# A change to a kernel

A Trainium2 kernel in raw Bass. Each change is traced through the code before it is run; then its result is given, and at the end why.

## The inputs

From the reference program:

~~~python
kernel_name = 'mk_metaformer_d1_conv_nchw256_0f2dba'
_drawn_inputs = setup_inputs
def setup_inputs(seed: int = 0):
    np.random.seed(seed)
    _w = jnp.asarray
    def _rec_inputs():
        import jax
        import jax.numpy as jnp
        _gk = jax.random.key(seed)
        x = -0.0009896 + 1 * jax.random.normal(jax.random.fold_in(_gk, 1), (2, 256, 56, 56), jnp.float32)
        return x
    x = _rec_inputs()
    def _L0_conv_setup():
        import jax, jax.numpy as jnp
        import numpy as np
        K = 7
        NH = 8
        def _window_start(L, k):
            i = jnp.arange(L)
            return jnp.clip(i - k // 2, 0, L - k)
        key = jax.random.key(seed)
        ks = jax.random.split(key, 5)
        B, C, H, W = (2, 256, 56, 56)
        return {'x': jax.random.normal(ks[0], (B, C, H, W), dtype=jnp.float32), 'w_qkv': jax.random.normal(ks[1], (3 * C, C), dtype=jnp.float32) * 0.02, 'b_qkv': jnp.zeros((3 * C,), dtype=jnp.float32), 'rpb': jax.random.normal(ks[2], (NH, 2 * K - 1, 2 * K - 1), dtype=jnp.float32) * 0.02, 'w_proj': jax.random.normal(ks[3], (C, C), dtype=jnp.float32) * 0.02, 'b_proj': jnp.zeros((C,), dtype=jnp.float32)}
    _L0_conv_all = _L0_conv_setup()
    _L0_conv_in = {k: v for k, v in _L0_conv_all.items() if k in ('w_qkv', 'b_qkv', 'rpb', 'w_proj', 'b_proj', )}
    del _L0_conv_all
    def _L0_ffn_setup():
        import jax, jax.numpy as jnp
        import numpy as np
        TOP_K = 2
        key = jax.random.key(seed)
        ks = jax.random.split(key, 4)
        B, L, D, H, E = (8, 4096, 256, 1024, 8)
        s = 0.02
        return {'x': jax.random.normal(ks[0], (B, L, D), jnp.float32), 'Wg': jax.random.normal(ks[1], (D, E), jnp.float32) * s, 'bg': jnp.zeros((E,), jnp.float32), 'W1': jax.random.normal(ks[2], (E, D, H), jnp.float32) * s, 'b1': jnp.zeros((E, H), jnp.float32), 'W2': jax.random.normal(ks[3], (E, H, D), jnp.float32) * s, 'b2': jnp.zeros((E, D), jnp.float32)}
    _L0_ffn_all = _L0_ffn_setup()
    _L0_ffn_in = {k: v for k, v in _L0_ffn_all.items() if k in ('Wg', 'bg', 'W1', 'b1', 'W2', 'b2', )}
    del _L0_ffn_all
    return {
        "x": x,
        "L0_conv_w_qkv": _L0_conv_in["w_qkv"],
        "L0_conv_b_qkv": _L0_conv_in["b_qkv"],
        "L0_conv_rpb": _L0_conv_in["rpb"],
        "L0_conv_w_proj": _L0_conv_in["w_proj"],
        "L0_conv_b_proj": _L0_conv_in["b_proj"],
        "L0_ffn_Wg": _L0_ffn_in["Wg"],
        "L0_ffn_bg": _L0_ffn_in["bg"],
        "L0_ffn_W1": _L0_ffn_in["W1"],
        "L0_ffn_b1": _L0_ffn_in["b1"],
        "L0_ffn_W2": _L0_ffn_in["W2"],
        "L0_ffn_b2": _L0_ffn_in["b2"],
    }
def setup_inputs(seed=0):
    import zlib
    import numpy as np
    out = dict(_drawn_inputs(seed))
    spreads = {'L0_conv_b_qkv': (0.0, 0.1),
     'L0_conv_b_proj': (0.0, 0.1),
     'L0_ffn_bg': (0.0, 0.1),
     'L0_ffn_b1': (0.0, 0.307),
     'L0_ffn_b2': (0.0, 0.1)}
    factors = {'L0_conv_w_qkv': 3.096, 'L0_conv_rpb': 28.237}
    for name, (base, spread) in spreads.items():
        noise = np.random.default_rng([zlib.crc32(name.encode()), seed]).standard_normal(out[name].shape)
        drawn = base * np.exp(spread * noise) if base else spread * noise
        out[name] = jnp.asarray(drawn.astype(out[name].dtype))
    for name, factor in factors.items():
        out[name] = (out[name] * factor).astype(out[name].dtype)
    return out
~~~

## The kernel

This version passes the check below. Parts that the changes do not touch are left out, as marked.

~~~python
import math
import concourse.bass as bass
from concourse import mybir
from contextlib import ExitStack
F32 = mybir.dt.float32
F16 = mybir.dt.float16
BF16 = mybir.dt.bfloat16
I32 = mybir.dt.int32
U32 = mybir.dt.uint32
ALU = mybir.AluOpType
ACT = mybir.ActivationFunctionType
AX = mybir.AxisListType
B, C, H, W = 2, 256, 56, 56
# ... lines 14 to 19 left out
QT = 112
# ... lines 21 to 24 left out
KEYS = KR * KCOL
BANDS = H // QR
COLS = W // QC
BAND = QR * W
# ... lines 29 to 38 left out
E, FH = 8, 1024
HC = FH // 128
ST = 256
CHOICES = 2 * TOKENS
HT = ST // 2
NT = ((CHOICES + E * (HT - 1)) // HT + 1) // 2
# ... lines 45 to 54 left out
WSCALE = 64.0
EW = KC * FH
# ... lines 57 to 62 left out
def attention_tiles(nc, c):
    def sb(name, shape, dt):
        return c.enter_context(nc.sbuf_tensor("h_" + name, shape, dt))
    def sem(name):
        return c.enter_context(nc.semaphore("h_" + name))
# ... lines 68 to 108 left out
def stage_a(nc, x, wqkv, bqk, brow, rpb, w1, ident, rpb_pad, rpb_cols, qk_hi, qk_lo, v_rows, bias, w1s, ht, q_mask, k_mask,
            ident16, bproj, op):
    with ExitStack() as c:
        def sb(name, shape, dt):
            return c.enter_context(nc.sbuf_tensor(name, shape, dt))
        def sem(name):
            return c.enter_context(nc.semaphore(name))
# ... lines 116 to 138 left out
        ps_q = c.enter_context(nc.psum_tensor("a_ps_q", [128, 4, 512], F32))
# ... lines 140 to 152 left out
        hi_ok = sem("a_hi_ok")
# ... lines 154 to 179 left out
        with nc.Block() as block:
            @block.sync
            def _(sp):
# ... lines 183 to 188 left out
                def step(s, tok, e, more):
# ... lines 190 to 196 left out
                    sp.dma_start(qk_hi[:, :, bass.ds(tok, BAND)], o_hi[:, s]).then_inc(stored_hi[s], 16)
                    sp.dma_start(qk_lo[:, :, bass.ds(tok, BAND)], o_lo[:, s]).then_inc(stored_lo[s], 16)
# ... lines 199 to 203 left out
                sp.dma_start(b_f[:, :], brow.to_broadcast([128, 2 * C])).then_inc(b_in, 16)
# ... lines 205 to 209 left out
                sp.dma_start(op["b_f"][:, :], bproj.to_broadcast([128, C])).then_inc(op["b_ld"], 16)
# ... lines 211 to 232 left out
            def _(dve):
# ... lines 234 to 258 left out
                def low_half(s):
                    dve.wait_ge(hi_ok, 1)
                    dve.sem_inc(hi_ok, -1)
                    dve.tensor_tensor(xt_lo[:, s], ps_t[:, :, 0:BAND], xt_hi[:, s], ALU.subtract).then_inc(xt_ok, 1)
                def step(s, ahead, last):
# ... lines 264 to 282 left out
                    for b in range(2):
                        dve.wait_ge(vh_ok, b + 1)
                        dve.tensor_tensor(v_part(s, b, 1), v_sum(b), v_part(s, b, 0), ALU.subtract).then_inc(vl_ok, 1)
# ... lines 286 to 308 left out
                dve.tensor_scalar(w_f[:, :, 0:C], w_f[:, :, 0:C], HD ** -0.5, None, ALU.mult).then_inc(scaled, 1)
# ... lines 310 to 313 left out
                dve.tensor_tensor(w_lo[:, :, :], w_f[:, :, :], w_hi[:, :, :], ALU.subtract).then_inc(w_ok, 1)
# ... lines 315 to 321 left out
                def projection_bias(n):
# ... lines 323 to 333 left out
                    if n < 2:
                        dve.tensor_tensor(b_f[:, :], b_f[:, :], b_part[:, :], ALU.subtract).then_inc(done, 1)
# ... lines 336 to 343 left out
            def _(act):
# ... lines 345 to 351 left out
                def high_half(s):
                    act.wait_ge(t_ok, 1)
                    act.sem_inc(t_ok, -1)
                    act.copy(xt_hi[:, s], ps_t[:, :, 0:BAND]).then_inc(hi_ok, 1)
# ... lines 356 to 359 left out
                def w1_scaled(s):
                    act.activation(w1_in[:, s], w1_in[:, s], ACT.Copy, scale=WSCALE).then_inc(w1_hi, 1)
# ... lines 362 to 401 left out
            def _(pool):
                def split_w1(s, e):
                    pool.wait_ge(w1_hi, 1)
                    pool.sem_inc(w1_hi, -1)
                    pool.tensor_tensor(w1_part(1, e, s), w1_in[:, s], w1_part(0, e, s), ALU.subtract).then_inc(w1_free, 1)
# ... lines 407 to 447 left out
            def _(pe):
# ... lines 449 to 458 left out
                def step(s, last):
                    pe.wait_ge(xt_ok, 1)
                    pe.sem_inc(xt_ok, -1)
                    for m in range(4):
                        if m < 2:
                            pe.matmul(ps_q[:, m, 0:BAND], b_rows[:, m * 128:(m + 1) * 128], even[:, :], start=True, stop=False)
                        for n in range(3 * KC):
                            (w, xx), k = parts[n % 3], n // 3
                            mm = pe.matmul(ps_q[:, m, 0:BAND], w[:, k, m * 128:(m + 1) * 128], xx[:, s, k, :],
                                           start=n == 0 and m >= 2, stop=n == 3 * KC - 1)
                        mm.then_inc(q_ok, 1)
# ... lines 470 to 473 left out
                    for t in range(TPG):
                        out = ps_v[0:QT, t // 2, (t % 2) * C:(t % 2 + 1) * C]
                        pe.matmul(out, even[:, 0:QT], b_rows[:, C:2 * C], start=True, stop=False)
                        for n in range(3 * KC):
                            (w, xx), k = parts[n % 3], n // 3
                            mm = pe.matmul(out, xx[:, s, k, t * QT:(t + 1) * QT], w[:, k, 2 * C:3 * C],
                                           start=False, stop=n == 3 * KC - 1)
                        if t % 2:
                            mm.then_inc(v_ok, 1)
# ... lines 483 to 490 left out
def projection_rows(nc, c):
    def sb(name, shape, dt):
        return c.enter_context(nc.sbuf_tensor("p_" + name, shape, dt))
    return {
# ... lines 495 to 499 left out
        "b_ld": c.enter_context(nc.semaphore("p_b_ld")), "b_step": c.enter_context(nc.semaphore("p_b_step")),
    }
def opening(nc, c):
    def sb(name, shape, dt):
        return c.enter_context(nc.sbuf_tensor("o_" + name, shape, dt, side="right"))
    def sem(name):
        return c.enter_context(nc.semaphore("o_" + name))
# ... lines 507 to 525 left out
def stage_b(nc, qk_hi, qk_lo, v_rows, bias, q_mask, k_mask, ident16, attn, x, wproj, wg, bg, ident, consts, tri,
            tok_no, tile_consts, op, ht):
    with ExitStack() as c:
        def sb(name, shape, dt):
            return c.enter_context(nc.sbuf_tensor(name, shape, dt))
        def sem(name):
            return c.enter_context(nc.semaphore(name))
# ... lines 533 to 544 left out
        ps_s = c.enter_context(nc.psum_tensor("b_ps_s", [128, 4, 512], F32))
# ... lines 546 to 552 left out
        hi_ok = sem("b_hi_ok")
# ... lines 554 to 581 left out
        with nc.Block() as block:
            @block.sync
            def _(sp):
# ... lines 585 to 618 left out
                sp.dma_start(op["b_g"][:, :], bg.to_broadcast([128, E])).then_inc(op["k_in"], 16)
# ... lines 620 to 636 left out
            def _(pe):
# ... lines 638 to 641 left out
                def scores(j, opens):
# ... lines 643 to 648 left out
                    for u in range(2):
                        hp = 2 * (j % SPT) + u
                        for rows, q, k in ((128, q_st1, k_st1), (96, q_st2, k_st2)):
                            mm = pe.matmul(ps_s[:, j % 4, u * KEYS:(u + 1) * KEYS],
# ... lines 653 to 656 left out
                    mm.then_inc(s_ok, 1)
# ... lines 658 to 711 left out
            def _(dve):
# ... lines 713 to 724 left out
                def pair(off, first, last):
# ... lines 726 to 729 left out
                    def cast(j):
                        used[p_ok] += 2
                        dve.wait_ge(p_ok, used[p_ok])
                        dve.tensor_copy(p16[:, j % RING, 0:K2], s_sb[:, j % RING, :]).then_inc(hi_ok, 1)
# ... lines 734 to 738 left out
                    def normalise(n):
# ... lines 740 to 742 left out
                        for h in range(2):
                            lanes = slice(h * TQ, (h + 1) * TQ)
                            done = dve.tensor_tensor(
# ... lines 746 to 749 left out
                    def release(ends):
                        take(scaled)
                        dve.sem_inc(o_end if ends else o_out, 1)
# ... lines 753 to 822 left out
            def _(pool):
                pool.memset(p16[:, :, 2 * K2:2 * K2 + 32], 0.0).then_inc(clear, 1)
                def pair(first, last):
                    used = 0
                    for k in range(STEPS + (CAST_LAG if last else 0)):
                        j = earlier(k, CAST_LAG, first)
                        if j is not None and j < STEPS and j % 2:
                            used += 2
                            pool.wait_ge(hi_ok, used)
                            for m in (j - 1, j):
                                pool.tensor_tensor(p16[:, m % RING, K2:2 * K2], s_sb[:, m % RING, :], p16[:, m % RING, 0:K2],
                                                   ALU.subtract).then_inc(lo_ok, 1)
                    pool.sem_inc(hi_ok, -used)
# ... lines 836 to 839 left out
def stage_c(nc, x, attn, w2, b1, b2, ident16, x1_out, slots_dram, spare, carry, w2s, keep, op):
    with ExitStack() as c:
        def sb(name, shape, dt):
            return c.enter_context(nc.sbuf_tensor(name, shape, dt))
        def sem(name):
            return c.enter_context(nc.semaphore(name))
# ... lines 846 to 867 left out
        first = sb("c_first", [1, E + 1], F32)
# ... lines 869 to 873 left out
        expert_f = sb("c_expert_f", [1, NT], F32)
        ps_a = c.enter_context(nc.psum_tensor("c_ps_a", [128, KC, 512], F32))
        ps_p = c.enter_context(nc.psum_tensor("c_ps_p", [128, 2, 512], F32))
        ps_x = c.enter_context(nc.psum_tensor("c_ps_x", [128, KC, 512], F32))
        ps_g = c.enter_context(nc.psum_tensor("c_ps_g", [128, 512], F32))
        ps_r = c.enter_context(nc.psum_tensor("c_ps_r", [128, 512], F32))
# ... lines 880 to 884 left out
        tile_no = tc[0:1, E + 1:E + 1 + NT]
        full_at = tc[0:1, E + 1 + NT:E + 1 + NT + MAXT]
# ... lines 887 to 901 left out
        hi_ok = sem("c_hi_ok")
        lo_ok = sem("c_lo_ok")
        g_ok = sem("c_g_ok")
# ... lines 905 to 921 left out
        def w2_part(n, p):
            e, s = p // 2, p % 2
            return w2s[:, e, n, s * WCH:(s + 1) * WCH]
        parts = [[] if i < 2 else [i - 2] if i < 10 else [2 * i - 12, 2 * i - 11] for i in range(STEPS_C)]
        with nc.Block() as block:
            @block.sync
            def _(sp):
# ... lines 929 to 941 left out
                for i in range(STEPS_C):
# ... lines 943 to 953 left out
                    if i == 1:
                        sp.dma_start(keep["id"][:, :], ident16).then_inc(keep_in, 16)
                        sp.dma_start(keep["b1"][:, :], b1).then_inc(keep_in, 16)
                        sp.dma_start(keep["b2"][:, :, :].rearrange("p e c -> p (e c)"), b2.to_broadcast([128, E * C])
                                     ).then_inc(keep_in, 16)
                        sp.dma_start(x1_out[TOKENS:TOKENS + ST, :], x[0:ST, :]).then_inc(spare_in, 16)
                    if 2 <= i < 2 + SPARE // ST:
                        n = E * CAP + (i - 2) * ST
                        sp.dma_start(slots_dram[n:n + ST, :], spare).then_inc(spare_in, 16)
                sp.wait_ge(pad_ok, 1)
                for e in range(E // 2):
                    row = sp.value_load(pad_no[0:1, e:e + 1], min_val=0, max_val=ROWS - ST)
                    sp.dma_start(slots_dram[bass.ds(row, ST), :], spare).then_inc(pad_in, 16)
# ... lines 967 to 969 left out
                sp.wait_ge(spare_in, 16 * (SPARE // ST + 1))
                sp.wait_ge(pad_in, 16 * E)
            @block.tensor
            def _(pe):
                def turn(dst, src, n, done):
                    for k in range(KC):
                        for g in range(n):
                            last = pe.transpose(dst[:, k, g * 128:(g + 1) * 128], src[:, g, k * 128:(k + 1) * 128], id_c[:, :])
                    last.then_inc(done, 1)
                def turn_attention(i):
# ... lines 980 to 982 left out
                    turn(ps_a, a_sb[:, i % 2], groups(i), a_tr)
# ... lines 984 to 993 left out
                def turn_xn(i):
# ... lines 995 to 997 left out
                    turn(ps_x, xn[:, i % 2], groups(i), x_tr)
# ... lines 999 to 1010 left out
                def gate_logits(i):
# ... lines 1012 to 1018 left out
                    last.then_inc(g_ok, 1)
# ... lines 1020 to 1037 left out
            def _(act):
# ... lines 1039 to 1054 left out
                def high_half(i):
# ... lines 1056 to 1059 left out
                    act.copy(xs16[:, i % XS_RING, 0:n, 0:C], xn[:, i % 2, 0:n]).then_inc(hi_ok, 1)
# ... lines 1061 to 1064 left out
                def high_w2(p):
                    act.wait_ge(w2_ld[p % 2], 16 * (p // 2 + 1))
                    act.activation(w2_part(0, p), w_in[:, p % 2], ACT.Copy, scale=WSCALE).then_inc(w2_hi, 1)
# ... lines 1068 to 1080 left out
                for e in range(E // 2, E):
                    row = act.value_load(pad_no[0:1, e:e + 1], min_val=0, max_val=ROWS - ST)
                    act.dma_start(slots_dram[bass.ds(row, ST), :], spare).then_inc(pad_in, 16)
            @block.gpsimd
            def _(pool):
                def send(i):
# ... lines 1087 to 1089 left out
                    for b in range(2 * groups(i)):
                        pool.indirect_dma_start(out=slots_dram, out_offset=bass.IndirectOffsetOnAxis(
# ... lines 1092 to 1097 left out
            def _(dve):
# ... lines 1099 to 1103 left out
                def residual(i):
# ... lines 1105 to 1110 left out
                    if n == GPS:
                        dve.tensor_tensor(x1[:, s].rearrange("p (b g) c -> p b (g c)", b=2), ps_p[:, :, :],
                                          x_sb[:, s].rearrange("p (b g) c -> p b (g c)", b=2), ALU.add).then_inc(add_ok, 1)
                    else:
                        dve.tensor_tensor(x1[:, s, 0:n, :].rearrange("p g c -> p (g c)"), ps_p[:, 0, 0:n * C],
                                          x_sb[:, s, 0:n, :].rearrange("p g c -> p (g c)"), ALU.add).then_inc(add_ok, 1)
# ... lines 1117 to 1123 left out
                def scales(i):
# ... lines 1125 to 1127 left out
                    dve.scalar_tensor_tensor(shift[:, s, 0:n], st2[:, s, 0:n, 0], -1.0, rs[:, s, 0:n], ALU.mult, ALU.mult
                                             ).then_inc(ab_ok, 1)
                def choose(i):
# ... lines 1131 to 1134 left out
                    dve.wait_ge(g_ok, i + 1)
# ... lines 1136 to 1140 left out
                    link(dve.tensor_tensor(lg, ps_g[:, 0:n * E].rearrange("p (g e) -> p g e", g=n),
                                           b_g[:, :].rearrange("p (a e) -> p a e", a=1).to_broadcast([128, n, E]), ALU.add))
# ... lines 1143 to 1148 left out
                    dve.tensor_tensor(hot[:, s, 0:2 * n, :].rearrange("p (g k) e -> p g k e", k=2),
                                      iota.rearrange("p (a b e) -> p a b e", a=1, b=1).to_broadcast([128, n, 2, E]),
                                      top_i[:, 0:n, 0:2].rearrange("p g (k a) -> p g k a", a=1).to_broadcast([128, n, 2, E]),
                                      ALU.is_equal).then_inc(hot_ok, 1)
                def place(i):
                    r, s, n = i % XS_RING, i % 2, 2 * groups(i)
                    dve.wait_ge(rank_ok, i + 1)
                    dve.tensor_tensor(pos[:, 0:n, :], ps_r[:, 0:n * E].rearrange("p (b e) -> p b e", e=E),
                                      carry[:, :].rearrange("p (a e) -> p a e", a=1).to_broadcast([128, n, E]), ALU.add)
                    link(dve.tensor_copy(xs[:, r, 0:n // 2, TAIL], tok_sb[:, begin(i):begin(i + 1)]))
                    dve.tensor_tensor(carry[:, :], ps_r[:, n * E:(n + 1) * E], carry[:, :], ALU.add).then_inc(pos_ok, 1)
                    link(dve.tensor_tensor(pos[:, 0:n, :], pos[:, 0:n, :], hot[:, s, 0:n, :], ALU.mult))
                    link(dve.tensor_reduce(row_f[:, 0:n], pos[:, 0:n, :], AX.X, ALU.add))
                    dve.tensor_copy(slot[:, r, 0:n], row_f[:, 0:n]).then_inc(row_ok, 1)
                def low_half(i):
                    r, n = i % XS_RING, groups(i)
                    dve.wait_ge(hi_ok, i + 1)
                    dve.tensor_tensor(xs16[:, r, 0:n, C:2 * C], xn[:, i % 2, 0:n], xs16[:, r, 0:n, 0:C], ALU.subtract
                                      ).then_inc(lo_ok, 1)
                def low_w2(p):
                    dve.wait_ge(w2_hi, p + 1)
                    dve.scalar_tensor_tensor(w2_part(1, p), w_in[:, p % 2], WSCALE, w2_part(0, p), ALU.mult, ALU.subtract
                                             ).then_inc(w2_free, 1)
                def tables():
# ... lines 1173 to 1176 left out
                    link(dve.tensor_tensor(cnt[:, :], carry[0:1, :], at_expert[:, 0:E], ALU.subtract))
                    link(dve.tensor_tensor(fill[:, :, :], cnt[:, :].rearrange("p (e a) -> p e a", a=1
                                                                              ).to_broadcast([1, E, MAXT]),
                                           full_at.rearrange("p (a n) -> p a n", a=1).to_broadcast([1, E, MAXT]), ALU.is_gt))
                    link(dve.tensor_reduce(n_t[:, :], fill[:, :, :], AX.X, ALU.add))
                    link(dve.tensor_tensor_scan(n_end[:, 1:E + 1], ones[:, :], n_t[:, :], 0.0, ALU.mult, ALU.add))
                    link(dve.scalar_tensor_tensor(first[:, :], n_end[:, :], -float(ST), at_expert, ALU.mult, ALU.add))
                    link(dve.tensor_tensor(past[:, :, :], tile_no.rearrange("p (t a) -> p t a", a=1).to_broadcast([1, NT, E]),
                                           n_end[:, 1:E + 1].rearrange("p (a e) -> p a e", a=1).to_broadcast([1, NT, E]),
                                           ALU.is_ge))
                    link(dve.tensor_reduce(expert_f[:, :], past[:, :, 0:E - 1], AX.X, ALU.add))
                    dve.tensor_copy(keep["tile_expert"][:, :], expert_f[:, :])
                    link(dve.tensor_tensor(jump[:, :], first[:, 1:E + 1], first[:, 0:E], ALU.subtract))
                    link(dve.tensor_tensor(move[:, :, :], past[:, :, :], jump[:, :].rearrange("p (a e) -> p a e", a=1
                                                                                            ).to_broadcast([1, NT, E]),
                                           ALU.mult))
                    link(dve.tensor_reduce(start[:, :], move[:, :, :], AX.X, ALU.add))
                    link(dve.scalar_tensor_tensor(keep["row_no"][:, :], tile_no, float(ST), start[:, :], ALU.mult, ALU.add))
# ... lines 1195 to 1207 left out
def tables():
# ... lines 1209 to 1211 left out
    order = np.concatenate([np.arange(PAIR0), np.arange(NT - PAIRS, NT), np.arange(PAIR0, NT - PAIRS)])
    tiles = [CAP * np.arange(E + 1), order, ST * np.arange(MAXT) + HT, E - np.arange(E), HT * (np.arange(E) % 2)]
# ... lines 1214 to 1216 left out
    spare = np.zeros((ST, ROW), np.int32)
    spare[:, TAIL] = TOKENS + np.arange(ST)
    tok_no = 128 * np.arange(TOKENS // 128)[None] + p
    return (np.concatenate(route, 1).astype(np.float32), np.concatenate(tiles)[None].astype(np.float32), tri,
            spare, tok_no.astype(np.int32))
C_CONSTS = 2 * E
T_CONSTS = E + 1 + NT + MAXT + 2 * E
def stage_e(nc, slots_dram, out, w1s, w2s, keep, tc, cf):
    with ExitStack() as c:
        def sb(name, shape, dt):
            return c.enter_context(nc.sbuf_tensor(name, shape, dt))
        def sem(name):
            return c.enter_context(nc.semaphore(name))
        U = 4
# ... lines 1231 to 1241 stand in the diff
        euler = sb("e_euler", [128, 2], F32)
        invert = sb("e_invert", [128, 2], F32)
        gap = sb("e_gap", [128, U, 2, 2], F32)
        ex = sb("e_ex", [128, 2], F32)
        gate = sb("e_gate", [128, U, 2], F32)
        y_sb = sb("e_y", [128, 2, 2, C], F32)
        rest = sb("e_rest", [1, E], F32)
        some = sb("e_some", [1, E], F32)
        count = sb("e_count", [1, E], F32)
        ones = sb("e_ones", [1, E], F32)
        begins = sb("e_begins", [1, E], F32)
        pick = sb("e_pick", [1, E, E], F32)
        pick_no = sb("e_pick_no", [1, 2, E, E], F32)
        half_no = sb("e_half_no", [1, 2, E], F32)
        taken = sb("e_taken", [1, E], F32)
        full_no = sb("e_full_no", [1, 2, E], F32)
        half_expert = sb("e_half_expert", [1, E], I32)
        half_row = sb("e_half_row", [1, E], I32)
        ps_x = c.enter_context(nc.psum_tensor("e_ps_x", [128, 2 * 4 * 128], F16))
        ps_h = c.enter_context(nc.psum_tensor("e_ps_h", [128, 4, 512], F32))
# ... lines 1262 to 1267 stand in the diff
        xt_ok = sem("e_xt_ok")
        h_ok = sem("e_h_ok")
        g_ok = sem("e_g_ok")
        hi_ok = sem("e_hi_ok")
        gs_ok = sem("e_gs_ok")
        y_ok = sem("e_y_ok")
        yf_ok = sem("e_yf_ok")
        y_out = sem("e_y_out")
        y_free = sem("e_y_free")
        y_done = sem("e_y_done")
# ... lines 1278 to 1283 left out
        with nc.Block() as block:
            @block.sync
            def _(sp):
                def load(j, n):
                    row = sp.value_load(row_no[0:1, bass.ds(n, 1)], min_val=0, max_val=ROWS - ST)
                    sp.dma_start(xg[:, j], slots_dram[bass.ds(row, ST), :].rearrange("(h p) c -> p h c", p=128)
                                 ).then_inc(xg_in[j], 16)
                for j in range(U):
                    load(j, j)
                with sp.Fori(0, LOOPED // U - 1) as i:
                    for j in range(U):
                        sp.wait_ge(xg_free, 1)
                        sp.sem_inc(xg_free, -1)
                        load(j, U * (i + 1) + j)
                sp.wait_ge(halves_ok, 2)
                for n in range(LOOPED, NT):
                    sp.wait_ge(xg_free, 1)
                    sp.sem_inc(xg_free, -1)
                    if n not in halves:
                        load(n % U, n)
                        continue
                    for h in range(2):
                        u = 2 * (n - PAIR0) + h
                        row = sp.value_load(half_row[0:1, u:u + 1], min_val=0, max_val=ROWS - HT)
                        sp.dma_start(xg[:, n % U, h], slots_dram[bass.ds(row, HT), :]).then_inc(xg_in[n % U], 16)
            @block.gpsimd
            def _(pool):
                def weigh(j):
                    pool.wait_ge(gap_ok, 1)
                    pool.sem_inc(gap_ok, -1)
                    pool.tensor_tensor(ex[:, :], gap[:, j, :, 0], gap[:, j, :, 1], ALU.add).then_inc(sum_ok, 1)
                    pool.wait_ge(sum_ok, 1)
                    pool.sem_inc(sum_ok, -1)
                    pool.tensor_tensor(ex[:, :], euler[:, :], ex[:, :], ALU.pow).then_inc(pow_ok, 1)
                    pool.wait_ge(pow_ok, 1)
                    pool.sem_inc(pow_ok, -1)
                    pool.tensor_scalar(ex[:, :], ex[:, :], 1.0, None, ALU.add).then_inc(sum_ok, 1)
                    pool.wait_ge(sum_ok, 1)
                    pool.sem_inc(sum_ok, -1)
                    pool.tensor_tensor(gate[:, j, :], ex[:, :], invert[:, :], ALU.pow).then_inc(gate_ok, 1)
                    pool.wait_ge(gate_ok, 1)
# ... lines 1325 to 1342 stand in the diff
                            ap=xg[:, j, h, TAIL:TAIL + 1], axis=0), in_=y_sb[:, s, h, :], in_offset=None,
                            compute_op=ALU.add).then_inc(y_done, 16)
                pool.memset(euler[:, :], math.e)
                pool.memset(invert[:, :], -1.0).then_inc(gate_ok, 1)
                pool.wait_ge(gate_ok, 1)
                pool.sem_inc(gate_ok, -1)
                weigh(0)
                weigh(1)
                for j in range(U):
                    weigh((j + 2) % U)
                    send(j, j if j else None)
                with pool.Fori(1, LOOPED // U) as i:
                    for j in range(U):
                        weigh((j + 2) % U)
                        send(j, U * i + j)
                for n in range(LOOPED, NT):
                    if n + 2 < NT:
                        weigh((n + 2) % U)
                    send(n % U, n, n in halves)
                pool.wait_ge(y_done, 32 * NT)
            @block.tensor
            def _(pe):
                def turn(m):
                    landed = 32 if m in halves else 16
                    pe.wait_ge(xg_in[m % U], landed)
                    pe.sem_inc(xg_in[m % U], -landed)
                    for h in range(2):
                        for q in range(4):
                            last = pe.transpose(ps_x[:, (4 * h + q) * 128:(4 * h + q + 1) * 128],
                                                xg16[:, m % U, h, q * 128:(q + 1) * 128], id_e[:, :])
                    last.then_inc(x_tr, 1)
                def up(m, e, first):
                    s = m % 2
# ... lines 1376 to 1423 stand in the diff
                    return pe.value_load(half_expert[0:1, u:u + 1], min_val=0, max_val=E - 1)
                turn(0)
                up(0, expert(0), True)
                turn(1)
                with pe.Fori(0, LOOPED // U) as i:
                    e = expert(U * i)
                    for j in range(U):
# ... lines 1431 to 1437 stand in the diff
                pe.wait_ge(halves_ok, 2)
# ... lines 1439 to 1456 stand in the diff
                    if n in halves:
                        if n == PAIR0:
                            act.wait_ge(halves_ok, 2)
                        u = 2 * (n - PAIR0)
                        experts = [act.value_load(half_expert[0:1, u + h:u + h + 1], min_val=0, max_val=E - 1) for h in range(2)]
# ... lines 1462 to 1475 stand in the diff
                def link(ins, n):
                    ins.then_inc(table_step, 1)
                    dve.wait_ge(table_step, n)
                def row8(ap):
                    return ap.rearrange("p (a e) -> p a e", a=1)
                def column8(ap):
                    return ap.rearrange("p (e a) -> p e a", a=1)
                def half_tables():
                    at_expert = tc[0:1, 0:E]
                    k = E + 1 + NT + MAXT
                    want, half_at = tc[0:1, k:k + E], tc[0:1, k + E:k + 2 * E]
                    dve.memset(ones[:, :], 1.0)
                    dve.scalar_tensor_tensor(begins[:, :], keep["n_t"][:, :], float(ST), at_expert, ALU.mult, ALU.add)
                    for q, src in enumerate((row_no, tile_expert)):
                        last = dve.tensor_copy(full_no[:, q, :].rearrange("p (t a) -> p t a", a=2),
                                               src[0:1, PAIR0:PAIR0 + PAIRS].rearrange("p (t a) -> p t a", a=1
                                                                                       ).to_broadcast([1, PAIRS, 2]))
                    link(dve.scalar_tensor_tensor(rest[:, :], keep["n_t"][:, :], -float(ST), keep["cnt"][:, :],
                                                  ALU.mult, ALU.add), 1)
                    dve.tensor_tensor(full_no[:, 0, :], full_no[:, 0, :], half_at, ALU.add)
                    link(dve.tensor_scalar(some[:, :], rest[:, :], 0.0, None, ALU.is_gt), 2)
                    link(dve.tensor_tensor_scan(count[:, :], ones[:, :], some[:, :], 0.0, ALU.mult, ALU.add), 3)
                    link(dve.tensor_tensor(count[:, :], count[:, :], some[:, :], ALU.mult), 4)
                    link(dve.tensor_tensor(pick[:, :, :], row8(count[:, :]).to_broadcast([1, E, E]),
                                           column8(want).to_broadcast([1, E, E]), ALU.is_equal), 5)
                    dve.tensor_reduce(taken[:, :], pick[:, :, :], AX.X, ALU.add)
                    dve.tensor_tensor(pick_no[:, 0], pick[:, :, :], row8(begins[:, :]).to_broadcast([1, E, E]), ALU.mult)
                    link(dve.tensor_tensor(pick_no[:, 1], pick[:, :, :], row8(cf[0:1, 0:E]).to_broadcast([1, E, E]), ALU.mult), 6)
                    dve.tensor_scalar(taken[:, :], taken[:, :], -1.0, 1.0, ALU.mult, ALU.add)
                    link(dve.tensor_reduce(half_no[:, :, :], pick_no[:, :, :, :], AX.X, ALU.add), 7)
                    link(dve.tensor_tensor(full_no[:, :, :], full_no[:, :, :],
                                           row8(taken[:, :]).to_broadcast([1, 2, E]), ALU.mult), 8)
                    for q, dst in enumerate((half_row, half_expert)):
                        dve.tensor_tensor(dst[:, :], full_no[:, q, :], half_no[:, q, :], ALU.add).then_inc(halves_ok, 1)
                def take_x(m, n, apart=False):
                    j, s = m % U, m % 2
                    if apart:
                        u = 2 * (n - PAIR0)
                        experts = [dve.value_load(half_expert[0:1, u + h:u + h + 1], min_val=0, max_val=E - 1) for h in range(2)]
                    else:
                        e = dve.value_load(tile_expert[0:1, bass.ds(n, 1)], min_val=0, max_val=E - 1)
                        experts = (e, e)
                    dve.wait_ge(x_tr, 1)
                    dve.sem_inc(x_tr, -1)
                    dve.tensor_copy(xt[:, s].rearrange("p h q n -> p (h q n)").bitcast(I32), ps_x[:, :].bitcast(I32)
                                    ).then_inc(xt_ok, 1)
                    for h in range(2):
                        last = dve.tensor_scalar(gap[:, j, h, :], xg_f[:, j, h, TAIL + 1 + E:TAIL + 3 + E],
                                                 xg_f[:, j, h, bass.ds(experts[h] + (TAIL + 1), 1)], 80.0, ALU.subtract, ALU.min)
                    last.then_inc(gap_ok, 1)
# ... lines 1526 to 1559 stand in the diff
                take_x(1, 1)
                for j in range(U):
                    split(1 - j % 2)
                    take_x(j + 2, j + 2)
                    take_y(j, j, j < 2)
                with dve.Fori(1, LOOPED // U) as i:
                    for j in range(U):
                        split(1 - j % 2)
                        take_x(j + 2, U * i + j + 2)
                        take_y(j, U * i + j, False)
                dve.wait_ge(halves_ok, 2)
                for n in range(LOOPED, NT):
                    if n + 1 < NT:
# ... lines 1573 to 1579 stand in the diff
def masks():
    import numpy as np
    q = np.zeros((32, QR, W), np.float16)
    for i in range(QR):
        q[i, i, :] = 1
    for w in range(W):
        q[QR + w % MODC, :, w] = 1
    k = np.full((3, 32, KR, W), NEG, np.float16)
    for cls, r in enumerate((0, 1, BANDS - 1)):
        r0 = QR * r + row_offset(r)
# ... lines 1590 to 1596 left out
def program(nc, t, out):
# ... lines 1598 to 1606 left out
    with ExitStack() as c:
        w1s = c.enter_context(nc.sbuf_tensor("w1s", [128, E, 2, EW], F16))
        op = projection_rows(nc, c)
        with ExitStack() as d:
            bias = d.enter_context(nc.sbuf_tensor("bias", [2 * TQ, HP, BIAS_R, BIAS_C], F32))
            ht = attention_tiles(nc, d)
            stage_a(nc, t["x"], t["wqkv"], t["bqk"], t["brow"], t["rpb"], t["w1"], t["ident"], rpb_pad, rpb_cols,
                    qk_hi, qk_lo, v_rows, bias, w1s, ht, t["q_mask"], t["k_mask"], t["ident16"], t["bproj"], op)
# ... lines 1615 to 1617 left out
        w2s = c.enter_context(nc.sbuf_tensor("w2s", [128, E, 2, EW], F16))
        carry = c.enter_context(nc.sbuf_tensor("carry", [128, E], F32))
        keep = {n: c.enter_context(nc.sbuf_tensor(f"keep_{n}", shape, dt)) for n, shape, dt in (
            ("id", [128, 128], F16), ("b1", [128, E * HC], F32), ("b2", [128, E, C], F32),
            ("tile_expert", [1, NT], I32), ("row_no", [1, NT], I32), ("n_t", [1, E], F32), ("cnt", [1, E], F32))}
        stage_c(nc, t["x_tiles"], attn, t["w2"], t["b1"], t["b2"], t["ident16"], out, slots, t["spare"], carry, w2s, keep, op)
        stage_e(nc, slots, out, w1s, w2s, keep, op["tc"], op["cf"])
def kernel(**inputs):
# ... lines 1626 to 1634 left out
    arrays = {
# ... lines 1636 to 1646 left out
        "b1": inputs["L0_ffn_b1"].reshape(E * HC, 128).T,
        "w2": inputs["L0_ffn_W2"].reshape(E, HC, 128, C).transpose(2, 0, 1, 3).reshape(128, E, EW),
# ... lines 1649 to 1663 left out
    out = nc.dram_tensor("out", [TOKENS + ST, C], F32, kind="ExternalOutput").ap()
# ... lines 1665 to 1668 left out
~~~

## The check

Each version is built for the chip and then run in the instruction-level simulator with its race detector on. The run must end, and the outputs must be finite and agree with the reference within bounds. A version can fail by a data race, a semaphore race, a deadlock, NaN or inf, wrong values, a read of memory that it has not written, or a refusal by the build. The simulator fills memory that was never written with NaN and refuses most reads of bytes that still belong to an earlier tile. The race detector takes semaphore waits and drains, with what follows from them, as order. Queue order serves between TensorE's matmuls and transposes, except in the row-tile case below; on another engine it does not order a compute instruction's write after an earlier compute instruction's read, whatever the distance. It also counts as data races, when nothing orders them, two engines on one PSUM bank and 32-partition quadrant, reads included; two matmuls from different row tiles of one tiling mode into one bank and quadrant; and two Pool instructions in which different Q7 cores both read or both write the same 16 partitions, the cores being counted from each operand's start partition. A wait on an engine's compute instruction covers its earlier compute instructions. Most reads of SBUF or PSUM bytes last written under another tensor's name are refused, padding included.

## Change 1, to the kernel above

~~~diff
--- before.py
+++ after.py
@@ -1231,11 +1231,12 @@
         LOOPED = NT // U * U - 2 * U
         assert LOOPED + 2 <= PAIR0
         halves = range(PAIR0, PAIR0 + PAIRS)
+        PARTS = (0, 10, 20, 30, 39, 48)
         id_e, b1_sb, b2_sb = keep["id"], keep["b1"], keep["b2"]
         tile_expert, row_no = keep["tile_expert"], keep["row_no"]
         xg = sb("e_xg", [128, U, 2, ROW], I32)
         xt = sb("e_xt", [128, 2, 2, 4, 128], F16)
-        gf = sb("e_gf", [128, 4, ST], F32)
+        gf = sb("e_gf", [128, HC, ST], F32)
         g_hi = sb("e_g_hi", [128, 2, HC, ST], F16)
         g_lo = sb("e_g_lo", [128, 2, HC, ST], F16)
         y_f = sb("e_y_f", [128, 2, 2, C], F32)
@@ -1262,6 +1263,10 @@
         ps_y = c.enter_context(nc.psum_tensor("e_ps_y", [128, 2, 512], F32))
         xg16 = xg[:, :, :, :].bitcast(F16)
         xg_f = xg[:, :, :, :].bitcast(F32)
+        def hidden(hc):
+            return ps_h[:, hc % 4, 0:ST]
+        def result(h, ends):
+            return (ps_h if ends else ps_y)[:, h, 0:C]
         xg_in = [sem(f"e_xg_in{i}") for i in range(U)]
         xg_free = sem("e_xg_free")
         x_tr = sem("e_x_tr")
@@ -1325,18 +1330,18 @@
                     pool.sem_inc(gate_ok, -1)
                 def send(j, n, apart=False):
                     s = j % 2
-                    pool.wait_ge(yf_ok, 1)
-                    pool.sem_inc(yf_ok, -1)
-                    if n is not None:
-                        pool.wait_ge(y_done, 32 * n)
-                        pool.sem_inc(xg_free, 1)
                     for h in range(2):
-                        last = pool.tensor_scalar(y_sb[:, s, h, :], y_f[:, s, h, :], gate[:, j, h:h + 1], None, ALU.mult)
-                    last.then_inc(y_out, 1)
-                    pool.wait_ge(y_out, 1)
-                    pool.sem_inc(y_out, -1)
-                    pool.sem_inc(y_free, 1)
-                    for h in range(2):
+                        pool.wait_ge(yf_ok, 1)
+                        pool.sem_inc(yf_ok, -1)
+                        pool.tensor_scalar(y_sb[:, s, h, :], y_f[:, s, h, :], gate[:, j, h:h + 1], None, ALU.mult
+                                           ).then_inc(y_out, 1)
+                        pool.wait_ge(y_out, 1)
+                        pool.sem_inc(y_out, -1)
+                        if h:
+                            pool.sem_inc(y_free, 1)
+                        elif n is not None:
+                            pool.wait_ge(y_done, 32 * n)
+                            pool.sem_inc(xg_free, 1)
                         if h and apart:
                             pool.wait_ge(y_done, 32 * n + 16)
                         pool.indirect_dma_start(out=out, out_offset=bass.IndirectOffsetOnAxis(
@@ -1376,48 +1381,56 @@
                     pe.wait_ge(xt_ok, 1)
                     pe.sem_inc(xt_ok, -1)
                     for hc in range(HC):
-                        if not first or hc >= 4:
-                            pe.wait_ge(gs_ok, hc - 3 + (0 if first else HC))
+                        if hc >= 4:
+                            pe.wait_ge(g_ok, hc - 3)
+                        elif not first:
+                            pe.wait_ge(gs_ok, hc + 5)
                         n = 0
                         for k in range(KC):
                             for w, p in ((0, 0), (0, 1), (1, 0)):
                                 a = k * FH + hc * 128
-                                mm = pe.matmul(ps_h[:, hc % 4, 0:ST],
-                                               w1s[:, bass.ds(e, 1), w, a:a + 128].rearrange("p a n -> p (a n)"),
+                                mm = pe.matmul(hidden(hc), w1s[:, bass.ds(e, 1), w, a:a + 128].rearrange("p a n -> p (a n)"),
                                                xt[:, s, :, 2 * p + k, :], start=n == 0, stop=n == 3 * KC - 1)
                                 n += 1
                         mm.then_inc(h_ok, 1)
                     if not first:
                         pe.sem_inc(gs_ok, -HC)
-                def up_halves(m, experts):
+                def down(m, j, experts, first=0, last=6 * HC):
+                    s = j % 2
+                    if first == 0 and m != NT - 1:
+                        pe.wait_ge(gs_ok, 1)
+                    for i in range(first, last):
+                        h, n = i // (3 * HC), i % (3 * HC)
+                        hc, (g, w) = n // 3, ((g_hi, 0), (g_hi, 1), (g_lo, 0))[n % 3]
+                        a = hc * C
+                        mm = pe.matmul(result(h, m == NT - 1), g[:, s, hc, h * 128:(h + 1) * 128],
+                                       w2s[:, bass.ds(experts[h], 1), w, a:a + C].rearrange("p a n -> p (a n)"),
+                                       start=n == 0, stop=n == 3 * HC - 1)
+                        if n == 3 * HC - 1:
+                            mm.then_inc(y_ok, 1)
+                def up_halves(m, experts, now):
                     s = m % 2
                     pe.wait_ge(xt_ok, 1)
                     pe.sem_inc(xt_ok, -1)
+                    pe.wait_ge(gs_ok, HC)
                     for hc in range(HC):
-                        pe.wait_ge(gs_ok, hc - 3 + HC)
+                        if hc >= 4:
+                            pe.wait_ge(g_ok, hc - 3)
                         for h, e in enumerate(experts):
                             n = 0
                             for k in range(KC):
                                 for w, p in ((0, 0), (0, 1), (1, 0)):
                                     a = k * FH + hc * 128
-                                    mm = pe.matmul(ps_h[:, hc % 4, h * HT:(h + 1) * HT],
+                                    mm = pe.matmul(hidden(hc)[:, h * HT:(h + 1) * HT],
                                                    w1s[:, bass.ds(e, 1), w, a:a + 128].rearrange("p a n -> p (a n)"),
                                                    xt[:, s, h, 2 * p + k, :], start=n == 0, stop=n == 3 * KC - 1)
                                     n += 1
                         mm.then_inc(h_ok, 1)
-                    pe.sem_inc(gs_ok, -HC)
-                def down(m, experts):
-                    s = m % 2
-                    for h in range(2):
-                        n = 0
-                        for hc in range(HC):
-                            for g, w in ((g_hi, 0), (g_hi, 1), (g_lo, 0)):
-                                a = hc * C
-                                mm = pe.matmul(ps_y[:, s, h * C:(h + 1) * C], g[:, s, hc, h * 128:(h + 1) * 128],
-                                               w2s[:, bass.ds(experts[h], 1), w, a:a + C].rearrange("p a n -> p (a n)"),
-                                               start=n == 0, stop=n == 3 * HC - 1)
-                                n += 1
-                    mm.then_inc(y_ok, 1)
+                        if hc == 3:
+                            pe.wait_ge(gs_ok, HC + 1)
+                            pe.sem_inc(gs_ok, -HC)
+                        if hc >= 3:
+                            down(m - 1, m - 1, now, PARTS[hc - 3], PARTS[hc - 2])
                 def expert(n):
                     return pe.value_load(tile_expert[0:1, bass.ds(n, 1)], min_val=0, max_val=E - 1)
                 def expert_of_half(u):
@@ -1431,7 +1444,7 @@
                         after = expert(U * i + j + 1)
                         up(j + 1, after, False)
                         turn(j + 2)
-                        down(j, (e, e))
+                        down(None, j, (e, e))
                         e = after
                 e = expert(LOOPED)
                 now = (e, e)
@@ -1439,18 +1452,20 @@
                 for n in range(LOOPED, NT):
                     if n + 1 == NT:
                         pe.wait_ge(gs_ok, HC)
+                        down(n, n, now)
                     elif n + 1 in halves:
                         u = 2 * (n + 1 - PAIR0)
-                        up_halves(n + 1, (expert_of_half(u), expert_of_half(u + 1)))
                         after = (expert_of_half(u), expert_of_half(u + 1))
+                        up_halves(n + 1, after, now)
+                        turn(n + 2)
+                        now = after
                     else:
                         e = expert(n + 1)
-                        after = (e, e)
                         up(n + 1, e, False)
-                    if n + 2 < NT:
-                        turn(n + 2)
-                    down(n, now)
-                    now = after
+                        if n + 2 < NT:
+                            turn(n + 2)
+                        down(n, n, now)
+                        now = (e, e)
             @block.scalar
             def _(act):
                 for n in range(NT):
@@ -1462,14 +1477,14 @@
                         for hc in range(HC):
                             act.wait_ge(h_ok, n * HC + hc + 1)
                             for h, e in enumerate(experts):
-                                last = act.activation(gf[:, hc % 4, h * HT:(h + 1) * HT], ps_h[:, hc % 4, h * HT:(h + 1) * HT],
+                                last = act.activation(gf[:, hc, h * HT:(h + 1) * HT], hidden(hc)[:, h * HT:(h + 1) * HT],
                                                       ACT.Gelu, bias=b1_sb[:, bass.ds(e * HC + hc, 1)], scale=1.0 / WSCALE)
                             last.then_inc(g_ok, 1)
                         continue
                     e = act.value_load(tile_expert[0:1, n:n + 1], min_val=0, max_val=E - 1)
                     for hc in range(HC):
                         act.wait_ge(h_ok, n * HC + hc + 1)
-                        act.activation(gf[:, hc % 4, :], ps_h[:, hc % 4, 0:ST], ACT.Gelu,
+                        act.activation(gf[:, hc, :], hidden(hc), ACT.Gelu,
                                        bias=b1_sb[:, bass.ds(e * HC + hc, 1)], scale=1.0 / WSCALE).then_inc(g_ok, 1)
             @block.vector
             def _(dve):
@@ -1526,34 +1541,31 @@
                 def split(s):
                     for hc in range(HC):
                         dve.wait_ge(g_ok, hc + 1)
-                        dve.tensor_copy(g_hi[:, s, hc, :], gf[:, hc % 4, :]).then_inc(hi_ok, 1)
+                        if hc == HC - 1:
+                            dve.sem_inc(g_ok, -HC)
+                        dve.tensor_copy(g_hi[:, s, hc, :], gf[:, hc, :]).then_inc(hi_ok, 1)
                         dve.wait_ge(hi_ok, hc + 1)
-                        dve.tensor_tensor(g_lo[:, s, hc, :], gf[:, hc % 4, :], g_hi[:, s, hc, :], ALU.subtract
+                        dve.tensor_tensor(g_lo[:, s, hc, :], gf[:, hc, :], g_hi[:, s, hc, :], ALU.subtract
                                           ).then_inc(gs_ok, 1)
-                    dve.sem_inc(g_ok, -HC)
                     dve.sem_inc(hi_ok, -HC)
-                def take_y(j, n, begins, apart=False):
+                def take_y(j, n, begins, apart=False, ends=False):
                     s = j % 2
                     if apart:
                         u = 2 * (n - PAIR0)
                         experts = [dve.value_load(half_expert[0:1, u + h:u + h + 1], min_val=0, max_val=E - 1) for h in range(2)]
                     else:
                         e = dve.value_load(tile_expert[0:1, bass.ds(n, 1)], min_val=0, max_val=E - 1)
-                    dve.wait_ge(y_ok, 1)
-                    dve.sem_inc(y_ok, -1)
-                    if not begins:
-                        dve.wait_ge(y_free, 1)
-                        dve.sem_inc(y_free, -1)
-                    if apart:
-                        for h in range(2):
-                            last = dve.scalar_tensor_tensor(
-                                y_f[:, s, h], ps_y[:, s, h * C:(h + 1) * C], 1.0 / WSCALE,
-                                b2_sb[:, bass.ds(experts[h], 1), :].rearrange("p a c -> p (a c)"), ALU.mult, ALU.add)
-                        last.then_inc(yf_ok, 1)
-                        return
-                    dve.scalar_tensor_tensor(y_f[:, s], ps_y[:, s, :].rearrange("p (h c) -> p h c", h=2),
-                                             1.0 / WSCALE, b2_sb[:, bass.ds(e, 1), :].to_broadcast([128, 2, C]),
-                                             ALU.mult, ALU.add).then_inc(yf_ok, 1)
+                        experts = (e, e)
+                    for h in range(2):
+                        dve.wait_ge(y_ok, 1)
+                        dve.sem_inc(y_ok, -1)
+                        if not begins and h == 0:
+                            dve.wait_ge(y_free, 1)
+                            dve.sem_inc(y_free, -1)
+                        dve.scalar_tensor_tensor(
+                            y_f[:, s, h], result(h, ends), 1.0 / WSCALE,
+                            b2_sb[:, bass.ds(experts[h], 1), :].rearrange("p a c -> p (a c)"), ALU.mult, ALU.add
+                            ).then_inc(yf_ok, 1)
                 half_tables()
                 take_x(0, 0)
                 split(0)
@@ -1573,7 +1585,7 @@
                         split((n + 1) % 2)
                     if n + 2 < NT:
                         take_x((n + 2) % U, n + 2, n + 2 in halves)
-                    take_y(n % U, n, False, n in halves)
+                    take_y(n % U, n, False, n in halves, n == NT - 1)
 def col_windows(q):
     s = min(max(q - HALF, 0), W - WIN)
     return s, s + WIN
~~~

### Trace

1. Hunks in order:
- `PARTS` is added. `gf` grows from 4 to `HC` = 8 slots, from 4096 to 8192 bytes per partition.
- `hidden(hc)` names `ps_h` bank hc % 4. `result(h, ends)` names bank h of `ps_y`, or of `ps_h` for the last tile.
- `send` handles each half separately: `yf_ok`, `y_out`, and a later `y_done` wait and `xg_free`.
- `up` waits on `g_ok` for hc >= 4. `down` gains a `gs_ok` wait, ranges and one `y_ok` per half. `up_halves` interleaves `down(m - 1)`.
- The loop and tail calls on TensorE change; in the halves branch `turn(n + 2)` has no guard.
- ScalarE indexes `gf[:, hc]`.
- `split` lowers `g_ok` earlier. `take_y` works per half.

2. Constants. TOKENS = 2·56·56 = 6272 and CHOICES = 12544. NT = ((12544 + 8·127)//128 + 1)//2 = (105 + 1)//2 = 53. LOOPED = 52 - 8 = 44. `full_no` of E = 8 viewed as `(t a)` with a=2 gives PAIRS = 4.

3. Do `up`'s waits protect the `ps_h` banks? In `up(m)` with m >= 1, hc = 0 waits `gs_ok` >= 5. That is the split of (m-1, hc 4), which followed the Gelu that read bank 0. hc = 3 waits for 8. hc = 4 waits `g_ok` >= 1, the Gelu of (m, 0), which read bank 0; hc = 7 waits for 4, bank 3. In `up(0)` hc = 4 to 7 wait 1 to 4 from zero. Every reuse follows its reader.

4. Can stale `g_ok` counts meet those waits? `split(m-1)` waits `g_ok` >= 8, does `sem_inc(g_ok, -HC)`, then issues the copy and the subtract whose increment is `gs_ok`'s eighth. TensorE passes `gs_ok` >= 8 at hc = 3 before any `g_ok` wait of tile m, so the subtraction is done. ScalarE may already have added k for tile m; 8 + k - 8 = k. The next subtraction needs eight Gelus of tile m, the last of which follows TensorE's hc = 7 wait. Both sides are ordered. `up(1)` is the first to lower `gs_ok`, after the 8 of `split(0)`.

5. `gf` reuse: Gelu (m, h) overwrites slot h, read by split (m-1, h). For h < 4, `h_ok` follows `gs_ok` >= h + 5; for h >= 4 it follows `gs_ok` >= 8. The old reader is finished in each case.

6. `ps_y` no longer alternates by s, so does `down(j)` overwrite banks that `take_y(j-1)` reads? After `up(j+1)` lowers `gs_ok` by 8, `pe.wait_ge(gs_ok, 1)` needs the first subtract of `split(j+1)`. VectorE's order is `take_y(j-1)`, `split(j+1)`, `take_x(j+2)`, `take_y(j)`. The check lets a wait cover that engine's earlier instructions, so both reads are done. Writing bank 1 while VectorE reads bank 0 is not a collision under the Trainium skill's PSUM page, whose rule is bank × quadrant.

7. Could that wait be circular? `split(j+1)` needs Gelus of `up(j+1)`, already issued, and `take_y(j-1)` needs `down(j-1)`, issued earlier. `turn(j+2)` precedes it and needs the xg load released by `send(j-1)`, which also needs only `down(j-1)` and earlier DMAs. `take_x(j+2)` comes after `split(j+1)`. No cycle.

8. `up_halves(m)`: `gs_ok` >= 8 frees all `ps_h` banks and completes `g_hi`/`g_lo` of m-1. hc 0 to 3 issue; `gs_ok` >= 9 then needs only Gelu (m,0) and `take_y(m-2)`. Subtracting 8 leaves at least 1, so the first `down` part passes its wait. The parts at hc = 3..7 are 0-10, 10-20, 20-30, 30-39, 39-48: all 6·HC = 48 matmuls. Element 23 ends h = 0 and 47 ends h = 1, each raising `y_ok`. Interrupted sums stay in `ps_y` banks while `start=True` matmuls clear only `ps_h` banks, so no `has_written` bit of an open group is cleared. In a `ps_h` bank the h = 0 half is closed before h = 1 starts, in other columns.

9. After `up_halves(m)` `gs_ok` holds only the progress of split m. A following `up` waits 5..8 and a following `up_halves` waits 8; both agree. `now` is the previous tile's expert pair during the call and is replaced after it.

10. Last tile, n = 52: `wait_ge(gs_ok, HC)` completes `split(52)` and all Gelus. `down(52)` writes `ps_h` banks 0 and 1, last read by those Gelus; `take_y` gets `ends` = True and reads the same banks. `take_y(51)` may still read `ps_y`, which is untouched.

11. Is unguarded `turn(n + 2)` in range? The last halves tile is PAIR0 + 3, with n + 2 = PAIR0 + 4. This needs PAIR0 <= 48; the assert gives PAIR0 >= 46. The line defining PAIR0 is left out. `order` appends `np.arange(PAIR0, NT - PAIRS)` after the paired tiles, a part that is empty only for PAIR0 = 49. The printed lines suggest full tiles after the pairs but do not prove it.

12. `g_hi`/`g_lo` overwrite: `split(j+2)` follows `take_y(j)`, which took both `y_ok`. The second comes on the last matmul, and matmuls complete in program order per the Trainium skill's TensorE page. `xt[m % 2]` is rewritten after `split(m-1)` saw eight Gelus, hence after `up(m-2)`.

13. `send` now writes `y_sb[:, s, 0]` before `wait_ge(y_done, 32 * n)`. Does the DMA of `send(n-2)` still read it? `send(n-1)` waited for 32(n-1) before issuing its own DMAs; exactly that many increments had been issued then, so all DMAs up to `send(n-2)` had landed. For n = 2, `send(1)` waited 32, covering `send(0)`. For n = 44 the wait of 32·43 covers 42. The same holds for h = 1.

14. Accumulates into `out`: tile n's first DMA still follows `y_done` >= 32n, and `apart` adds 32n + 16 before the second. `xg_free` still follows 32n, after tile n-1's offsets were used. NT - 1 = 52 releases serve NT - U = 49 loads.

15. Handshakes per half: `yf_ok` and `y_ok` get two increments per tile and two take-downs, each from one ordered producer. `y_free` is raised once, after h = 1's `y_out`, and taken at h = 0, so both halves of `y_f[s]` are read before being rewritten. Each `y_out` wait precedes its DMA.

16. Operands: the per-half `scalar_tensor_tensor` has one PSUM input and fp32 `b2_sb`. A slice of `hidden(hc)` is a slice of an AP, as with `at_expert[:, 0:E]`. SBUF: w1s and w2s take 131072, keep about 9.2 KiB, xg about 8.5 KiB, xt 4, gf 8, g 16, y 8 KiB. That is about 182 KiB against roughly 208, before the unseen remainders; the 4 KiB likely fits.

17. Weighing: no printed line gives a fault. The riskiest new access is the single-buffered `ps_y`, closed by `pe.wait_ge(gs_ok, 1)` in `down` and `gs_ok` >= `HC + 1` in `up_halves`; the early `y_sb` write is closed by the previous send's `y_done` wait. The unseen PAIR0 is the remaining doubt. The forecast is a pass.

Verdict before the run: it passes the check (chance of passing: 88 in 100).

### Result

The version passed the check. It also gave the right result on a Trainium2 chip.

## Why change 1 passed

A near version failed with a data race:

~~~text
PsumBankConflict: PSUM bank conflict (core 0): PE WRITE(e_ps_h) and the earlier Activation READ(e_ps_h) both use PSUM bank 1, partitions 0-31, and nothing orders them: the earlier instruction is Activation instruction #1078 and engine PE is only synchronized with Activation instructions through #1077.
Prior Instruction I-15127 : ACT Activation out=[dt.float32@e_gf_set:[[2048, 128], [1, 256]]] in=[dt.float32@e_ps_h_set:[[2048, 128], [1, 256]], dt.float32@keep_b1_set:R[Activation_tmp_15125][[64, 128], [1, 1]], 0.015625, 0] func=ActivationFunctionType.Gelu  update:S[e_g_ok]++1
[cut]
~~~

From that version to this one (the hunks that bear on the fault; 7 others are left out):

~~~diff
--- before.py
+++ after.py
@@ -1259,10 +1260,12 @@
         half_row = sb("e_half_row", [1, E], I32)
         ps_x = c.enter_context(nc.psum_tensor("e_ps_x", [128, 2 * 4 * 128], F16))
-        ps_h = c.enter_context(nc.psum_tensor("e_ps_h", [128, 4, 2, ST], F32))
+        ps_h = c.enter_context(nc.psum_tensor("e_ps_h", [128, 4, 512], F32))
         ps_y = c.enter_context(nc.psum_tensor("e_ps_y", [128, 2, 512], F32))
         xg16 = xg[:, :, :, :].bitcast(F16)
         xg_f = xg[:, :, :, :].bitcast(F32)
         def hidden(hc):
-            return ps_h[:, hc % 4, hc // 4, :]
+            return ps_h[:, hc % 4, 0:ST]
+        def result(h, ends):
+            return (ps_h if ends else ps_y)[:, h, 0:C]
         xg_in = [sem(f"e_xg_in{i}") for i in range(U)]
         xg_free = sem("e_xg_free")
@@ -1379,6 +1382,8 @@
                     pe.sem_inc(xt_ok, -1)
                     for hc in range(HC):
-                        if not first:
-                            pe.wait_ge(gs_ok, hc + 1)
+                        if hc >= 4:
+                            pe.wait_ge(g_ok, hc - 3)
+                        elif not first:
+                            pe.wait_ge(gs_ok, hc + 5)
                         n = 0
                         for k in range(KC):
@@ -1391,11 +1396,13 @@
                     if not first:
                         pe.sem_inc(gs_ok, -HC)
-                def down(m, experts, first=0, last=6 * HC):
-                    s = m % 2
+                def down(m, j, experts, first=0, last=6 * HC):
+                    s = j % 2
+                    if first == 0 and m != NT - 1:
+                        pe.wait_ge(gs_ok, 1)
                     for i in range(first, last):
                         h, n = i // (3 * HC), i % (3 * HC)
                         hc, (g, w) = n // 3, ((g_hi, 0), (g_hi, 1), (g_lo, 0))[n % 3]
                         a = hc * C
-                        mm = pe.matmul(ps_y[:, s, h * C:(h + 1) * C], g[:, s, hc, h * 128:(h + 1) * 128],
+                        mm = pe.matmul(result(h, m == NT - 1), g[:, s, hc, h * 128:(h + 1) * 128],
                                        w2s[:, bass.ds(experts[h], 1), w, a:a + C].rearrange("p a n -> p (a n)"),
                                        start=n == 0, stop=n == 3 * HC - 1)
@@ -1408,4 +1415,6 @@
                     pe.wait_ge(gs_ok, HC)
                     for hc in range(HC):
+                        if hc >= 4:
+                            pe.wait_ge(g_ok, hc - 3)
                         for h, e in enumerate(experts):
                             n = 0
@@ -1530,11 +1542,12 @@
                     for hc in range(HC):
                         dve.wait_ge(g_ok, hc + 1)
+                        if hc == HC - 1:
+                            dve.sem_inc(g_ok, -HC)
                         dve.tensor_copy(g_hi[:, s, hc, :], gf[:, hc, :]).then_inc(hi_ok, 1)
                         dve.wait_ge(hi_ok, hc + 1)
                         dve.tensor_tensor(g_lo[:, s, hc, :], gf[:, hc, :], g_hi[:, s, hc, :], ALU.subtract
                                           ).then_inc(gs_ok, 1)
-                    dve.sem_inc(g_ok, -HC)
                     dve.sem_inc(hi_ok, -HC)
-                def take_y(j, n, begins, apart=False):
+                def take_y(j, n, begins, apart=False, ends=False):
                     s = j % 2
                     if apart:
~~~

The easiest place to break is the reuse of the four `ps_h` banks inside one tile: `hidden(hc)` puts hc and hc + 4 in the same bank. In `up`, `pe.wait_ge(g_ok, hc - 3)` makes TensorE wait for the same tile's Gelu of hc - 4. `pe.wait_ge(gs_ok, hc + 5)` makes banks 0 to 3 wait for the previous tile's last Gelu on each. `up_halves` gets both through `gs_ok` >= `HC` and the same `g_ok` wait.

The near version used `ps_h[:, hc % 4, hc // 4, :]`, so hc and hc + 4 had different columns but one bank, and in `up` waited only for `gs_ok` >= hc + 1, of the previous tile (nothing in the first). Columns do not separate engines: the check counts bank and quadrant, and so does the Trainium skill's PSUM page. Its message is that conflict, a TensorE write against a Gelu read in bank 1. `ps_x` is 2 KiB per partition and is allocated before `ps_h`, so PSUM bank 1 is likely `ps_h`'s bank 0 and the pair hc 0 and hc 4, of one tile or of neighbouring tiles; the message does not name them.

Counts stay usable because `split` runs `dve.sem_inc(g_ok, -HC)` before the `take_x` whose `xt_ok` TensorE's next `up` or `up_halves` waits for; it now also runs before the work that raises `gs_ok` to 8. The now single-buffered `ps_y` is guarded by `pe.wait_ge(gs_ok, 1)` in `down`.

The trace in hindsight. The forecast was right. Steps 3 and 4 decided it: bank reuse and the `g_ok` reset; step 6 closes `ps_y`.

Step 7 is false where it says `send(j-1)` "also needs only `down(j-1)` and earlier DMAs": Pool runs `weigh` of tile j + 1 first, which needs `gap_ok` from `take_x(j+1)`. That follows `turn(j+1)`, issued before `turn(j+2)` and `down(j)`, so there is still no cycle.

Step 16 is false in "keep about 9.2 KiB": the printed shapes add to 9192 bytes, about 9.0 KiB. Its xg size rests on the left-out ROW.

Step 11 rested on the left-out PAIR0; the clean run settles that the unguarded `turn(n + 2)` is harmless here, and that the space suffices.

To carry over. When a change lets TensorE reuse a PSUM bank within one tile, check that each write waits for the last ScalarE or VectorE read of that bank and quadrant, whatever the columns, and, where the waits use the same values in every tile, that the awaited semaphore is lowered before the next tile's waits can see old counts.
